# A change to a kernel

A Trainium2 kernel in raw Bass. Each change is traced through the code before it is run; then its result is given, and at the end why.

## The inputs

From the reference program:

~~~python
kernel_name = 'mk_xattn_ffn_d1_seqx_r8_48dec6'
~~~

The reference program's inputs, by name, type and shape:

~~~text
x: float32 [64, 64, 128]
ctx_1024: float32 [64, 64, 128]
L0_xattn_Wq: float32 [128, 128]
L0_xattn_bq: float32 [128]
L0_xattn_Wk: float32 [128, 128]
L0_xattn_bk: float32 [128]
L0_xattn_Wv: float32 [128, 128]
L0_xattn_bv: float32 [128]
L0_xattn_Wo: float32 [128, 128]
L0_xattn_bo: float32 [128]
L0_ffn_gate_w: float32 [8, 128]
L0_ffn_w1: float32 [8, 128, 448]
L0_ffn_w2: float32 [8, 448, 128]
L0_ffn_w3: float32 [8, 128, 448]
~~~

## The kernel

This version passes the check below. Parts that the changes do not touch are left out, as marked.

~~~python
from contextlib import ExitStack
import numpy as np
import concourse.bass as bass
from concourse import mybir
ALU = mybir.AluOpType
ACT = mybir.ActivationFunctionType
F32 = mybir.dt.float32
F32R = mybir.dt.float32r
X = mybir.AxisListType.X
SEQS, SEQ, D = 64, 64, 128
HEADS = 16
HEAD = D // HEADS
EXPERTS, TOPK, FFN = 8, 2, 448
CAP = int(SEQ * TOPK / EXPERTS * 1.25)
EPS = 1e-5
P = 128
TOKENS = SEQS * SEQ
TILES = TOKENS // P
MACROS = TILES // 4
UNITS = TILES // 2
MT = 4 * P
GROUPS = 2
GH = HEADS // GROUPS
PAIRS = GH // 2
SLOTS = EXPERTS * CAP
HALF = SLOTS // 2
ESLOTS = SEQS * CAP
PARTS = 4
PS = ESLOTS // PARTS
CHUNKS = 4
LAST = CHUNKS - 1
REST = FFN - LAST * P
assert 2 * REST == P
EARLY = dict(wk=D, wv=D, bk=1, bq=1, ident=P)
LATE = dict(wq=D, wo=D, bv=1, bo=D, gate=EXPERTS, tri=P, headmask=GH, place=CAP, rank=EXPERTS)
def constants():
    p = np.arange(P)
    return dict(
        ident=np.eye(P, dtype=np.float32),
        tri=((p[:, None] // SEQ == p[None, :] // SEQ) & (p[:, None] <= p[None, :])).astype(np.float32),
        headmask=((p[:, None] % (GH * HEAD)) // HEAD == np.arange(GH)[None, :]).astype(np.float32),
        place=np.tile(np.arange(1, CAP + 1, dtype=np.float32), (P, 1)),
        rank=np.tile(np.arange(EXPERTS, 0, -1, dtype=np.float32), (P, 1)),
    )
def used(eng, semaphore, count):
    if not isinstance(count, int) or count > 0:
        eng.wait_ge(semaphore, count)
def steps(eng, n, stages, drain=None):
    depth = max(lag for lag, _ in stages)
    head = (depth + 3) // 2
    def slot(pair, u):
        for lag, stage in stages:
            parity = (u - lag) % 2
            half = pair + (u - lag - parity) // 2
            if isinstance(pair, int) and not 0 <= 2 * half + parity < n:
                continue
            stage(half, parity)
    for pair in range(min(head, n // 2)):
        slot(pair, 0)
        slot(pair, 1)
    if head < n // 2:
        with eng.Fori(head, n // 2) as pair:
            slot(pair, 0)
            slot(pair, 1)
    for t in range(n, n + depth):
        slot(t // 2, t % 2)
        if drain:
            drain(t - n)
def build(nc, x, ctx_t, early, late, w13, w2, out):
    with ExitStack() as stack:
        sem_names = {}
        def sem(name):
            sem_names[name] = stack.enter_context(nc.semaphore(name))
            return sem_names[name]
        ARENA = 212000
        arena = -(-nc.sbuf_base // 64) * 64
        stack.enter_context(nc.sbuf_tensor("arena", [P, ARENA], mybir.dt.uint8, align_bytes=64))
        top = {}
        def place(region, name, shape, dtype=F32):
            at = top.get(region, region)
            size = 4 * int(np.prod(shape[1:]))
            top[region] = at + size
            assert at + size <= ARENA, (name, at + size - ARENA)
            at += -at % 32
            top[region] = at + size
            return nc.alloc_sbuf_tensor_at(name, shape, dtype, offset=arena + at)
        A = 0
        q_all = place(A, "q_all", [P, TOKENS])
        k_all = place(A, "k_all", [P, TOKENS])
        v_all = place(A, "v_all", [P, TILES, D])
        x_all = place(A, "x_all", [P, TILES, D])
        A2 = 1
        top[A2] = 0
# ... lines 94 to 101 left out
        top[A4] = 0
        h_all = place(A4, "h_all", [P, TILES, D])
        ht_ring = place(A4, "ht_ring", [P, 2, MT])
        logits = place(A4, "logits", [P, TILES, EXPERTS])
        rt = [place(A4, f"route_{i}", [P, TILES, EXPERTS]) for i in range(8)]
        rs = [place(A4, f"route_s{i}", [P, TILES]) for i in range(6)]
        B = 81920
        x1_all = place(B, "x1_all", [P, TILES, D])
        C = B + 16384
        comb_t = place(C, "comb_t", [P, 2, TOKENS])
# ... lines 112 to 119 left out
        DD = C + 32768
# ... lines 121 to 124 left out
        ctx_ring = place(D1, "ctx_ring", [P, 2, MT])
        xn_ring = place(D1, "xn_ring", [P, 2, 4, D])
        xnt_ring = place(D1, "xnt_ring", [P, 2, MT])
        bv_rows = place(D1, "bv_rows", [P, D])
# ... lines 129 to 134 left out
        W = DD + 32768
# ... lines 136 to 141 left out
        K = W + 33792
# ... lines 143 to 164 left out
        ident, wq_sb, wk_sb, wv_sb, wo_sb, gate_sb, bq_sb, bk_sb, bv_sb, bo_sb = (
            cv[n] for n in ("ident", "wq", "wk", "wv", "wo", "gate", "bq", "bk", "bv", "bo"))
        ps = stack.enter_context(nc.psum_tensor("ps", [P, 8, 512], F32))
# ... lines 168 to 176 left out
        s_bop = sem("bo_product")
        s_bo = sem("bo_ready")
# ... lines 179 to 183 left out
        s_xb = sem("residual_ready")
        s_xnt = sem("xnt_product")
        s_xntc = sem("xnt_ready")
        s_kp = sem("k_product")
        s_vp = sem("v_product")
        s_qp = sem("q_product")
        s_k = sem("k_ready")
        s_v = sem("v_ready")
        s_q = sem("q_ready")
# ... lines 193 to 206 left out
        s_pj = sem("out_product")
# ... lines 208 to 243 left out
        s_os = [sem(f"out_stored{u}") for u in range(2)]
        def apart(eng):
            eng.sem_inc(s_apart, 1)
        def slots_at(slots, tile):
            return slots[:, bass.ds(tile * 2 * SLOTS, 2 * SLOTS)]
        def expert_slots(slots, e, part):
            seqs = SEQS // PARTS
            return slots[:, :].rearrange("p (b s) -> p b s", b=SEQS)[
                :, part * seqs:(part + 1) * seqs, bass.ds(e * CAP, CAP)]
        UP, BOTH, DOWN = (0, LAST), 2 * LAST, 2 * LAST + 1
        LOWER, UPPER = slice(0, REST), slice(REST, P)
        block = stack.enter_context(nc.Block())
        @block.sync
        def _(sp):
            x_v = x.rearrange("(t p) d -> p t d", p=P)
            sp.dma_start(early_sb[:, :], early).then_inc(s_early, 16)
            def load_ctx(half, u):
                used(sp, s_vp, 2 * half + u - 1)
                sp.dma_start(ctx_ring[:, u, :], ctx_t[:, bass.ds((2 * half + u) * MT, MT)]).then_inc(s_ctx[u], 16)
            load_ctx(0, 0)
            sp.dma_start(x_all[:, 0:4, :], x_v[:, 0:4, :]).then_inc(s_x[0], 16)
            sp.dma_start(late_sb[:, :], late).then_inc(s_late, 16)
            load_ctx(0, 1)
            for m in range(1, MACROS):
                sp.dma_start(x_all[:, 4 * m:4 * m + 4, :], x_v[:, 4 * m:4 * m + 4, :]).then_inc(s_x[m], 16)
            with sp.Fori(1, MACROS // 2) as half:
                load_ctx(half, 0)
                load_ctx(half, 1)
            def load_weights(half, u):
                used(sp, s_wlo, 2 * (2 * half + u - 1))
                e = 2 * half + u
                sp.dma_start(w13_raw[:, u, :], w13[:, bass.ds(e * 2 * FFN, 2 * FFN)]).then_inc(s_w[u], 16)
                sp.dma_start(w2_raw[:, u, :, :], w2[:, bass.ds(e * CHUNKS, CHUNKS), :]).then_inc(s_w[u], 16)
            load_weights(0, 0)
            load_weights(0, 1)
# ... lines 279 to 282 left out
            def store(half, u):
                m = 2 * half + u
                sp.wait_ge(s_oc, m + 1)
                sp.dma_start(out_v[:, bass.ds(4 * m, 4), :], out_ring[:, u, :, :]).then_inc(s_os[u], 16)
            store(0, 0)
            store(0, 1)
            with sp.Fori(1, MACROS // 2) as half:
                store(half, 0)
                store(half, 1)
            for u in range(2):
                sp.wait_ge(s_os[u], 16 * MACROS // 2)
        @block.gpsimd
        def _(pool):
            g = nc.gpsimd
            g.memset(half_neg[:, :], -0.5).then_inc(s_hneg, 1)
            pool.wait_ge(s_hneg, 1)
            def inverse_std(n, u, taken, ve, done):
                pool.wait_ge(taken, 4 * (n + 1))
                apart(pool)
                g.tensor_scalar(var_eps[:, u, :], meanvar[:, u, :, 1], EPS, None, ALU.add).then_inc(ve, 1)
                pool.wait_ge(ve, n + 1)
                g.tensor_tensor(rstd[:, u, :], var_eps[:, u, :], half_neg[:, :], ALU.pow).then_inc(done, 1)
            def ln1(half, u):
                n = 2 * half + u
                used(pool, s_xn, 4 * (n - 1))
                inverse_std(n, u, s_mv, s_ve, s_rstd)
            def clear_diagonals():
                g.memset(q_diag[:, :, :, :], 0.0).then_inc(s_zero, 1)
                g.memset(v_diag[:, :, :, :, :, :], 0.0).then_inc(s_zero, 1)
                g.memset(onehot[:, :, :, :, :].bitcast(F32), 0.0).then_inc(s_zero, 1)
            def residual(half, u):
                m = 2 * half + u
                if isinstance(m, int) and m == 0:
                    pool.wait_ge(s_bo, 1)
                g.tensor_tensor(x1_all[:, bass.ds(4 * m, 4), :], x_all[:, bass.ds(4 * m, 4), :],
                                bo_sb.unsqueeze(1).to_broadcast([P, 4, D]), ALU.add).then_inc(s_xb, 1)
            ln1(0, 0)
            clear_diagonals()
            ln1(0, 1)
            residual(0, 0)
            residual(0, 1)
            with pool.Fori(1, MACROS // 2) as half:
                ln1(half, 0)
                ln1(half, 1)
                residual(half, 0)
                residual(half, 1)
            def spread_k(half, u):
                s = 2 * half + u
                if isinstance(s, int) and s == 0:
                    pool.wait_ge(s_k, MACROS)
                used(pool, s_sc, s - 1)
                g.tensor_tensor(k_diag[:, u, :, :, :],
                                k_all[:, bass.ds(s * P, P)].rearrange("p (b k) -> p b k", b=2).unsqueeze(2)
                                .to_broadcast([P, 2, GH, SEQ]),
                                cv["headmask"].unsqueeze(1).unsqueeze(3).to_broadcast([P, 2, GH, SEQ]),
                                ALU.mult).then_inc(s_kd, 1)
            def normalise(half, u):
                n = 2 * half + u
                pool.wait_ge(s_rd, n + 1)
                e = probs[:, u, :].rearrange("p (n k) -> p n k", k=SEQ)
                g.tensor_tensor(e, e, rden[:, u, :].unsqueeze(2).to_broadcast([P, 2 * GH, SEQ]),
                                ALU.mult).then_inc(s_pn, 1)
            def keep_meanvar(half, u):
                n = 2 * half + u
                pool.wait_ge(s_mvt, n + 1)
                apart(pool)
                g.tensor_copy(meanvar2[:, bass.ds(n, 1), :], meanvar[:, u, 0:1, :]).then_inc(s_mv2, 1)
            def ln2_rstd(m):
                tiles = slice(4 * m, 4 * m + 4)
                pool.wait_ge(s_mv2, 4 * (m + 1))
                g.tensor_scalar(rstd2[:, tiles], meanvar2[:, tiles, 1], EPS, None, ALU.add).then_inc(s_ve2, 1)
                pool.wait_ge(s_ve2, m + 1)
                g.tensor_tensor(rstd2[:, tiles], rstd2[:, tiles], half_neg[:, :], ALU.pow).then_inc(s_rstd2, 1)
            steps(pool, TILES, [(0, spread_k), (2, normalise), (8, keep_meanvar)], drain=ln2_rstd)
            def split_weights(half, u):
                e = 2 * half + u
                pool.wait_ge(s_w[u], 32 * (half + 1))
                used(pool, s_dn, PARTS * (e - 1))
                apart(pool)
                g.tensor_copy(w13_hi[:, u, :], w13_raw[:, u, :]).then_inc(s_whi, 1)
                g.tensor_copy(w2_hi[:, u, :, :], w2_raw[:, u, :, :]).then_inc(s_whi, 1)
                pool.wait_ge(s_whi, 2 * (e + 1))
                g.tensor_tensor(w13_lo[:, u, :], w13_raw[:, u, :], w13_hi[:, u, :],
                                ALU.subtract).then_inc(s_wlo, 1)
                g.tensor_tensor(w2_lo[:, u, :, :], w2_raw[:, u, :, :], w2_hi[:, u, :, :],
                                ALU.subtract).then_inc(s_wlo, 1)
            split_weights(0, 0)
            split_weights(0, 1)
            def weigh_onehot(half, u):
                n = 2 * half + u
                pool.wait_ge(s_oh, n + 1)
                used(pool, s_ctp, n - 1)
                for b in range(2):
                    rows = slice(b * SEQ, (b + 1) * SEQ)
                    g.tensor_tensor(
                        comb[rows, u, :, :].rearrange("p t (e c) -> p t e c", e=EXPERTS),
                        onehot[rows, u, :, b, :].rearrange("p t (e c) -> p t e c", e=EXPERTS).bitcast(F32),
                        prob[rows, bass.ds(2 * n, 2), :].unsqueeze(3).to_broadcast([SEQ, 2, EXPERTS, CAP]),
                        ALU.mult).then_inc(s_cb, 1)
                    pool.wait_ge(s_cb, 2 * n + b + 1)
            steps(pool, UNITS, [(0, weigh_onehot)])
            with pool.Fori(1, EXPERTS // 2) as half:
                split_weights(half, 0)
                split_weights(half, 1)
        @block.scalar
        def _(act):
            s = nc.scalar
            act.wait_ge(s_early, 16)
            def project_copies(half, u):
                m = 2 * half + u
                act.wait_ge(s_kp, m + 1)
                s.activation(k_all[:, bass.ds(m * MT, MT)], ps[:, 2, :], ACT.Identity,
                             bias=bk_sb).then_inc(s_k, 1)
                act.wait_ge(s_xnt, m + 1)
                used(act, s_qp, m - 1)
                s.copy(xnt_ring[:, u, :], ps[:, 0, :]).then_inc(s_xntc, 1)
                act.wait_ge(s_vp, m + 1)
                s.copy(v_all[:, bass.ds(4 * m, 4), :], ps[:, 3, :].rearrange("p (t d) -> p t d", t=4)
                       ).then_inc(s_v, 1)
            def q_copy(half, u):
                m = 2 * half + u
                act.wait_ge(s_qp, m + 1)
                s.activation(q_all[:, bass.ds(m * MT, MT)], ps[:, 1, :], ACT.Identity,
                             bias=bq_sb).then_inc(s_q, 1)
            steps(act, MACROS, [(0, project_copies), (1, q_copy)])
            def spread_q(half, u):
                n = 2 * half + u
                if isinstance(n, int) and n == 0:
                    act.wait_ge(s_zero, 2)
                    act.wait_ge(s_q, MACROS)
                    act.wait_ge(s_v, MACROS)
                used(act, s_sc, n - 1)
                for g in range(GROUPS):
                    rows = slice(g * SEQ, (g + 1) * SEQ)
                    ins = s.copy(q_diag[rows, u, :, g * SEQ:(g + 1) * SEQ],
                                 q_all[rows, bass.ds(n * P, P)].rearrange("p (b q) -> p b q", b=2))
                ins.then_inc(s_qd, 1)
            def spread_v(half, u):
                n = 2 * half + u
                used(act, s_av, n - 1)
                for b in range(2):
                    src = v_all[b * SEQ:(b + 1) * SEQ, bass.ds(n, 1), :].rearrange(
                        "p o (g c h d) -> p (o g) c h d", g=2 * GROUPS, c=2, h=2)
                    for h in range(2):
                        to = v_diag[h * SEQ:(h + 1) * SEQ, u, b, :, :, :].rearrange("p g c n -> p (g c n)")
                        to = to.rearrange("p (g x) -> p g x", x=64)
                        first = HEAD * h
                        for c in range(2):
                            ins = s.copy(to[:, :, 48 * c + first:48 * c + first + HEAD], src[:, :, c, h, :])
                ins.then_inc(s_vd, 1)
            def exponential(half, u):
                n = 2 * half + u
                act.wait_ge(s_sub, n + 1)
                s.activation(probs[:, u, :], probs[:, u, :], ACT.Exp, scale=HEAD ** -0.5).then_inc(s_exp, 1)
            def probs_copy(half, u):
                n = 2 * half + u
                act.wait_ge(s_pt, n + 1)
                used(act, s_av, n - 1)
                s.copy(probs_t[:, u, :].rearrange("p (b n) -> p b n", b=2), ps[:, 4:6, :]).then_inc(s_ptc, 1)
            def o_copy(half, u):
                n = 2 * half + u
                act.wait_ge(s_av, n + 1)
                used(act, s_pj, n - 1)
                s.copy(ot_ring[:, u, :], ps[:, 6 + u, 0:P]).then_inc(s_otc, 1)
            def h_turn_copy(half, u):
                m = 2 * half + u
                act.wait_ge(s_htp, m + 1)
                used(act, s_lgp, m - 1)
                s.copy(ht_ring[:, u, :], ps[:, u, :]).then_inc(s_ht, 1)
            def h_high(half, u):
                m = 2 * half + u
                act.wait_ge(s_h, 4 * (m + 1))
                s.copy(h_hi[:, bass.ds(4 * m, 4), :], h_all[:, bass.ds(4 * m, 4), :]).then_inc(s_hhi, 1)
            def logits_copy(half, u):
                m = 2 * half + u
                act.wait_ge(s_lgp, m + 1)
                s.copy(logits[:, bass.ds(4 * m, 4), :],
                       ps[:, 2 + u, 0:4 * EXPERTS].rearrange("p (t e) -> p t e", t=4)).then_inc(s_lg, 1)
            def ln2_slot(i):
                if i == 0:
                    act.wait_ge(s_kd, TILES)
                for lag, stage in ((4, logits_copy), (2, h_turn_copy), (1, h_high)):
                    if 0 <= i - lag < MACROS:
                        stage((i - lag) // 2, (i - lag) % 2)
            steps(act, TILES, [(4, probs_copy), (2, exponential), (5, o_copy), (0, spread_q), (3, spread_v)],
                  drain=ln2_slot)
            for i in range(5, MACROS + 4):
                ln2_slot(i)
            act.wait_ge(s_rt, 2)
            s.activation(rt[1][:, :, :], rt[0][:, :, :], ACT.Exp).then_inc(s_rexp, 1)
            def slots_copy(half, u):
                n = 2 * half + u
                for t in range(2):
                    act.wait_ge(s_g[t], n + 1)
                    s.copy(slots_at(slots_hi, 2 * n + t), ps[:, 4 * u + t, 0:2 * SLOTS]).then_inc(s_gc[t], 1)
            def comb_copy(half, u):
                n = 2 * half + u
                act.wait_ge(s_ctp, n + 1)
                s.copy(comb_t[0:HALF, :, bass.ds(n * 2 * P, 2 * P)].rearrange("p h (t n) -> p h t n", t=2),
                       ps[0:HALF, 4 * u:4 * u + 4, 3 * P:4 * P].rearrange("p (h t) n -> p h t n", h=2)
                       ).then_inc(s_ctc, 1)
            steps(act, UNITS, [(0, slots_copy), (1, comb_copy)])
            def high_part(tile, part, c):
                rows = UPPER if c == LAST else slice(0, P)
                act.wait_ge(s_gt, tile * CHUNKS + c + 1)
                if c == 0:
                    used(act, s_dn, tile - 1)
                s.copy(gated_hi[rows, part % 2, c, :], gated[rows, c % 2, :]).then_inc(s_ghi, 1)
            def expert(half, u):
                for part in range(PARTS):
                    tile = (2 * half + u) * PARTS + part
                    for c in range(CHUNKS):
# ... lines 495 to 497 left out
                        if c == LAST:
                            s.activation(silu[UPPER, c % 2, :], ps[LOWER, BOTH, 0:PS], ACT.Silu).then_inc(s_si, 1)
                        else:
                            s.activation(silu[:, c % 2, :], ps[:, UP[0] + c, 0:PS], ACT.Silu).then_inc(s_si, 1)
                        if c > 0:
                            high_part(tile, part, c - 1)
                        elif not isinstance(tile, int) or tile > 0:
                            high_part(tile - 1, (part - 1) % PARTS, LAST)
            expert(0, 0)
# ... lines 507 to 511 left out
            def slot_copy(half, u):
                m = 2 * half + u
                for bank in range(0, 4, 2):
                    act.wait_ge(s_st[bank], m + 1)
                    used(act, s_cm, m - 1)
                    s.copy(slot_rows[0:HALF, u, 4 * bank:4 * bank + 4, :],
                           ps[0:HALF, bank, :].rearrange("p (n d) -> p n d", n=4)).then_inc(s_sr[bank], 1)
            steps(act, MACROS, [(0, slot_copy)])
        @block.vector
        def _(dve):
            v = nc.vector
            def norm_stats(src, n, u, bn, mv):
                for t in range(4):
                    v.bn_stats(stats[:, u, t, :], src[:, bass.ds(4 * n + t, 1), :].rearrange("p t d -> p (t d)")
                               ).then_inc(bn, 1)
                dve.wait_ge(bn, 4 * (n + 1))
                apart(dve)
                for t in range(4):
                    v.bn_aggr(meanvar[:, u, t, :], stats[:, u, t, :]).then_inc(mv, 1)
            def ln1_stats(m):
                u = m % 2
                dve.wait_ge(s_x[m], 16)
                norm_stats(x_all, m, u, s_bn, s_mv)
            def ln1_apply(half, u):
                m = 2 * half + u
                dve.wait_ge(s_rstd, m + 1)
                used(dve, s_xnt, m - 1)
                for t in range(4):
                    v.tensor_scalar(xn_ring[:, u, t, :].unsqueeze(1), x_all[:, bass.ds(4 * m + t, 1), :],
                                    meanvar[:, u, t, 0:1], rstd[:, u, t:t + 1],
                                    ALU.subtract, ALU.mult).then_inc(s_xn, 1)
            for m in range(MACROS + 1):
                if m < MACROS:
                    used(dve, s_xn, 4 * (m - 1))
                    ln1_stats(m)
                if m == 0:
                    dve.wait_ge(s_late, 16)
                    v.tensor_scalar(bv_rows[:, :], cv["tri"], 0.0, bv_sb, ALU.mult, ALU.add).then_inc(s_bvr, 1)
                if m == 1:
                    dve.wait_ge(s_bop, 1)
                    v.tensor_tensor(bo_sb, ps[:, 7, 0:D], bo_sb, ALU.add).then_inc(s_bo, 1)
                if m >= 1:
                    ln1_apply((m - 1) // 2, (m - 1) % 2)
            NB = 2 * GH
            def head_scores(u):
                return ps[:, 2 * u:2 * u + 2, :].rearrange("p b (h k) -> p (b h) k", k=SEQ)
            def maximum(half, u):
                n = 2 * half + u
                dve.wait_ge(s_sc, n + 1)
                v.tensor_reduce(row_max[:, u, :], head_scores(u), X, ALU.max).then_inc(s_mx, 1)
            def shift(half, u):
                n = 2 * half + u
                dve.wait_ge(s_mx, n + 1)
                used(dve, s_pt, n - 1)
                v.tensor_tensor(probs[:, u, :].rearrange("p (n k) -> p n k", k=SEQ), head_scores(u),
                                row_max[:, u, :].unsqueeze(2).to_broadcast([P, NB, SEQ]),
                                ALU.subtract).then_inc(s_sub, 1)
            def denominator(half, u):
                n = 2 * half + u
                dve.wait_ge(s_exp, n + 1)
                v.tensor_reduce(row_sum[:, u, :], probs[:, u, :].rearrange("p (n k) -> p n k", k=SEQ), X,
                                ALU.add).then_inc(s_sum, 1)
                dve.wait_ge(s_sum, n + 1)
                used(dve, s_pn, n - 1)
                v.reciprocal(rden[:, u, :], row_sum[:, u, :]).then_inc(s_rd, 1)
            def add_residual(half, u):
                n = 2 * half + u
                if isinstance(n, int) and n == 0:
                    dve.wait_ge(s_xb, MACROS)
                dve.wait_ge(s_pj, n + 1)
                v.tensor_tensor(x1_all[:, bass.ds(n, 1), :], ps[:, 6 + u, P:P + D].unsqueeze(1),
                                x1_all[:, bass.ds(n, 1), :], ALU.add).then_inc(s_x1, 1)
            def ln2_stats(half, u):
                n = 2 * half + u
                dve.wait_ge(s_x1, n + 1)
                used(dve, s_mvt, n - 1)
                apart(dve)
                v.bn_stats(stats[:, u, 0, :], x1_all[:, bass.ds(n, 1), :].rearrange("p t d -> p (t d)")
                           ).then_inc(s_bn2, 1)
            def ln2_meanvar(half, u):
                n = 2 * half + u
                dve.wait_ge(s_bn2, n + 1)
                used(dve, s_mv2, n - 1)
                apart(dve)
                v.bn_aggr(meanvar[:, u, 0, :], stats[:, u, 0, :]).then_inc(s_mvt, 1)
            def ln2_apply(half, u):
                m = 2 * half + u
                if m == 0:
                    dve.wait_ge(s_qd, TILES)
                dve.wait_ge(s_rstd2, m + 1)
                for t in range(4):
                    tile = bass.ds(4 * m + t, 1)
                    v.tensor_scalar(h_all[:, tile, :], x1_all[:, tile, :],
                                    meanvar2[:, tile, 0], rstd2[:, tile],
                                    ALU.subtract, ALU.mult).then_inc(s_h, 1)
            def h_low(half, u):
                m = 2 * half + u
                dve.wait_ge(s_hhi, m + 1)
                v.tensor_tensor(h_lo[:, bass.ds(4 * m, 4), :], h_all[:, bass.ds(4 * m, 4), :],
                                h_hi[:, bass.ds(4 * m, 4), :].bitcast(F32), ALU.subtract).then_inc(s_hlo, 1)
            def ln2_slot(m):
                if m < MACROS:
                    ln2_apply(m // 2, m % 2)
                if m >= 2:
                    h_low((m - 2) // 2, m % 2)
# ... lines 617 to 620 left out
            done = [0]
            def then(ins):
                done[0] += 1
                ins.then_inc(s_rt, 1)
                dve.wait_ge(s_rt, done[0])
            def wide(a):
                return a[:, :].unsqueeze(2).to_broadcast([P, TILES, EXPERTS])
            rank = cv["rank"].unsqueeze(1).to_broadcast([P, TILES, EXPERTS])
            dve.wait_ge(s_lg, MACROS)
            then(v.tensor_reduce(rs[0][:, :], logits[:, :, :], X, ALU.max))
            then(v.tensor_tensor(rt[0][:, :, :], logits[:, :, :], wide(rs[0]), ALU.subtract))
# ... lines 632 to 635 left out
            def first_largest(values, largest, equal, weighted, best, chosen):
                then(v.tensor_reduce(largest[:, :], values[:, :, :], X, ALU.max))
                then(v.tensor_tensor(equal[:, :, :], values[:, :, :], wide(largest), ALU.is_equal))
                then(v.tensor_tensor(weighted[:, :, :], equal[:, :, :], rank, ALU.mult))
                then(v.tensor_reduce(best[:, :], weighted[:, :, :], X, ALU.max))
                then(v.tensor_tensor(chosen[:, :, :], weighted[:, :, :], wide(best), ALU.is_equal))
# ... lines 642 to 649 left out
            def one_hot(half, u):
# ... lines 651 to 656 left out
                for b in range(2):
                    rows = slice(b * SEQ, (b + 1) * SEQ)
                    ins = v.tensor_tensor(
# ... lines 660 to 662 left out
                        ALU.is_equal)
                ins.then_inc(s_oh, 1)
            def slots_copy(half, u):
                n = 2 * half + u
                for t in range(2):
                    dve.wait_ge(s_g[2 + t], n + 1)
                    v.tensor_copy(slots_at(slots_lo, 2 * n + t), ps[:, 4 * u + 2 + t, 0:2 * SLOTS]
                                  ).then_inc(s_gc[2 + t], 1)
            steps(dve, UNITS, [(0, one_hot), (1, slots_copy)])
            def expert_out_copy(tile, e, part):
                dve.wait_ge(s_dn, tile + 1)
                v.tensor_copy(expert_slots(expert_out, e, part),
                              ps[:, DOWN, 0:PS].rearrange("p (b c) -> p b c", c=CAP)).then_inc(s_eo, 1)
            def low_part(tile, part, c):
                dve.wait_ge(s_ghi, tile * CHUNKS + c + 1)
                if c == 0:
                    used(dve, s_dn, tile - 1)
                rows, low = (UPPER, gated_hi[LOWER, part % 2, c, :]) if c == LAST else \
                    (slice(0, P), gated_lo[:, part % 2, c, :])
                v.tensor_tensor(low, gated[rows, c % 2, :], gated_hi[rows, part % 2, c, :].bitcast(F32),
                                ALU.subtract).then_inc(s_glo, 1)
            def expert(half, u):
                e = 2 * half + u
                for part in range(PARTS):
                    tile = e * PARTS + part
                    for c in range(CHUNKS):
# ... lines 689 to 693 left out
                        used(dve, s_glo, q - 1)
                        rows, bank = (UPPER, BOTH) if c == LAST else (slice(0, P), UP[1] + c)
                        v.tensor_tensor(gated[rows, c % 2, :], ps[rows, bank, 0:PS], silu[rows, c % 2, :],
                                        ALU.mult).then_inc(s_gt, 1)
                        if c > 0:
                            low_part(tile, part, c - 1)
                        elif not isinstance(tile, int) or tile > 0:
                            low_part(tile - 1, (part - 1) % PARTS, LAST)
                    if not isinstance(tile, int) or tile > 0:
                        expert_out_copy(tile - 1, e if part else e - 1, (part - 1) % PARTS)
            for i in range(4):
                dve.wait_ge(s_g[i], UNITS)
# ... lines 706 to 712 left out
            def slot_copy(half, u):
                m = 2 * half + u
                for bank in range(1, 4, 2):
                    dve.wait_ge(s_st[bank], m + 1)
                    used(dve, s_cm, m - 1)
                    v.tensor_copy(slot_rows[0:HALF, u, 4 * bank:4 * bank + 4, :],
                                  ps[0:HALF, bank, :].rearrange("p (n d) -> p n d", n=4)).then_inc(s_sr[bank], 1)
            def add_experts(half, u):
                m = 2 * half + u
                dve.wait_ge(s_cm, m + 1)
                used(dve, s_os[u], 16 * half)
                v.tensor_tensor(out_ring[:, u, :, :], ps[:, 4 + u, :].rearrange("p (t d) -> p t d", t=4),
                                x1_all[:, bass.ds(4 * m, 4), :], ALU.add).then_inc(s_oc, 1)
            steps(dve, MACROS, [(0, slot_copy), (1, add_experts)])
        @block.tensor
        def _(pe):
            mm = nc.tensor.matmul
            turn = nc.tensor.transpose
            pe.wait_ge(s_early, 16)
            def project(half, u):
                m = 2 * half + u
                pe.wait_ge(s_ctx[u], 16 * (half + 1))
                used(pe, s_k, m)
                mm(ps[:, 2, :], wk_sb, ctx_ring[:, u, :], start=True, stop=True).then_inc(s_kp, 1)
                used(pe, s_v, m)
                for t in range(4):
                    ins = mm(ps[:, 3, t * D:(t + 1) * D], ctx_ring[:, u, t * P:(t + 1) * P], wv_sb,
                             start=True, stop=True)
                ins.then_inc(s_vp, 1)
                if isinstance(m, int) and m == 0:
                    pe.wait_ge(s_bvr, 1)
                    mm(ps[:, 7, 0:D], bv_rows[:, :], wo_sb, start=True, stop=True).then_inc(s_bop, 1)
                pe.wait_ge(s_xn, 4 * (m + 1))
                used(pe, s_xntc, m)
                for t in range(4):
                    ins = turn(ps[:, 0, t * P:(t + 1) * P], xn_ring[:, u, t, :], ident)
                ins.then_inc(s_xnt, 1)
            def project_q(half, u):
                m = 2 * half + u
                pe.wait_ge(s_xntc, m + 1)
                used(pe, s_q, m)
                mm(ps[:, 1, :], wq_sb, xnt_ring[:, u, :], start=True, stop=True).then_inc(s_qp, 1)
            steps(pe, MACROS, [(0, project), (1, project_q)])
            def scores(half, u):
                n = 2 * half + u
                if isinstance(n, int) and n == 0:
                    pe.wait_ge(s_q, MACROS)
                    pe.wait_ge(s_v, MACROS)
                pe.wait_ge(s_qd, n + 1)
                pe.wait_ge(s_kd, n + 1)
                used(pe, s_sub, n - 1)
                for b in range(2):
                    ins = mm(ps[:, 2 * u + b, :], q_diag[:, u, b, :], k_diag[:, u, b, :, :], start=True, stop=True)
                ins.then_inc(s_sc, 1)
            def turn_probs(half, u):
                n = 2 * half + u
                pe.wait_ge(s_pn, n + 1)
                used(pe, s_ptc, n)
                for i in range(2 * PAIRS):
                    ins = turn(ps[:, 4 + i // 4, (i % 4) * P:(i % 4 + 1) * P], probs[:, u, i * P:(i + 1) * P], ident)
                ins.then_inc(s_pt, 1)
            def weigh(half, u):
                n = 2 * half + u
                pe.wait_ge(s_vd, n + 1)
                pe.wait_ge(s_ptc, n + 1)
                used(pe, s_x1, n - 1)
                for b in range(2):
                    for g in range(GROUPS):
                        for c in range(PAIRS):
                            rows = 32 * (2 * g + c // 2)
                            src = (b * PAIRS + c) * P + g * SEQ
                            ins = mm(ps[rows:rows + 32, 6 + u, b * SEQ:(b + 1) * SEQ], v_diag[:, u, b, g, c, :],
                                     probs_t[:, u, src:src + SEQ], start=(c % 2 == 0), stop=(c % 2 == 1))
                ins.then_inc(s_av, 1)
            def out_product(half, u):
                n = 2 * half + u
                pe.wait_ge(s_otc, n + 1)
                mm(ps[:, 6 + u, P:P + D], ot_ring[:, u, :], wo_sb, start=True, stop=True).then_inc(s_pj, 1)
            def h_turn(m):
                if m == 0:
                    pe.wait_ge(s_sub, TILES)
                pe.wait_ge(s_h, 4 * (m + 1))
                used(pe, s_ht, m - 1)
                for t in range(4):
                    ins = turn(ps[:, m % 2, t * P:(t + 1) * P], h_all[:, 4 * m + t, :], ident)
                ins.then_inc(s_htp, 1)
            def route(m):
                pe.wait_ge(s_ht, m + 1)
                used(pe, s_lg, m - 1)
                for t in range(4):
                    ins = mm(ps[:, 2 + m % 2, t * EXPERTS:(t + 1) * EXPERTS], ht_ring[:, m % 2, t * P:(t + 1) * P],
                             gate_sb, start=True, stop=True)
                ins.then_inc(s_lgp, 1)
            def ln2_slot(m):
                if m < MACROS:
                    h_turn(m)
                if m >= 2:
                    route(m - 2)
            steps(pe, TILES, [(0, scores), (2, turn_probs), (3, weigh), (4, out_product)], drain=ln2_slot)
            for m in range(4, MACROS + 2):
                ln2_slot(m)
            pe.wait_ge(s_rt, 17)
            mm(ps[:, 5, 0:TILES * EXPERTS], cv["tri"], rt[7][:, :, :], start=True, stop=True).then_inc(s_pos, 1)
            def gather(n, lo):
                u = n % 2
                if lo == 0:
                    pe.wait_ge(s_oh, n + 1)
                if n == 0:
                    pe.wait_ge(s_hlo if lo else s_hhi, MACROS)
                part = h_lo if lo else h_hi
                for t in range(2):
                    used(pe, s_gc[2 * lo + t], n - 1)
                if lo == 0:
                    used(pe, s_ctc, n - 1)
                for t in range(2):
                    mm(ps[:, 4 * u + 2 * lo + t, 0:2 * SLOTS], part[:, 2 * n + t, :], onehot[:, u, t, :, :],
                       start=True, stop=True).then_inc(s_g[2 * lo + t], 1)
            def turn_comb(n):
                u = n % 2
                pe.wait_ge(s_cb, 2 * (n + 1))
                for i in range(4):
                    pe.wait_ge(s_gc[i], n + 1)
                for h in range(2):
                    for t in range(2):
                        ins = turn(ps[0:HALF, 4 * u + 2 * h + t, 3 * P:4 * P],
                                   comb[:, u, t, h * HALF:(h + 1) * HALF], ident)
                ins.then_inc(s_ctp, 1)
            for n in range(UNITS + 1):
                if n < UNITS:
# ... lines 842 to 846 left out
            def up(tile, e, part, u):
                hi, lo = expert_slots(slots_hi, e, part), expert_slots(slots_lo, e, part)
                def products(bank, first, done):
                    to, cols = ps[:, bank, 0:PS], slice(first, first + P)
                    mm(to, w13_lo[:, u, cols], hi, start=True, stop=False)
                    mm(to, w13_hi[:, u, cols], lo, start=False, stop=False)
                    mm(to, w13_hi[:, u, cols], hi, start=False, stop=True).then_inc(done, 1)
                for c in range(LAST):
                    used(pe, s_si, (tile - 1) * CHUNKS + c + 1)
# ... lines 856 to 860 left out
            def down(tile, part, u):
                used(pe, s_eo, tile)
                bank, u2 = ps[:, DOWN, 0:PS], part % 2
                for c in range(LAST):
                    pe.wait_ge(s_ghi, tile * CHUNKS + c + 1)
                    mm(bank, w2_lo[:, u, c, :], gated_hi[:, u2, c, :], start=(c == 0), stop=False)
                    mm(bank, w2_hi[:, u, c, :], gated_hi[:, u2, c, :], start=False, stop=False)
                    pe.wait_ge(s_glo, tile * CHUNKS + c + 1)
# ... lines 869 to 871 left out
                pe.wait_ge(s_glo, (tile + 1) * CHUNKS)
                mm(bank, w2_hi[:, u, LAST, :], gated_hi[:, u2, LAST, :], start=False, stop=True).then_inc(s_dn, 1)
            def expert(half, u):
                e = 2 * half + u
                pe.wait_ge(s_wlo, 2 * (e + 1))
                for part in range(PARTS):
                    tile = e * PARTS + part
                    up(tile, e, part, u)
                    if not isinstance(tile, int) or tile > 0:
                        down(tile - 1, (part - 1) % PARTS, u if part else 1 - u)
# ... lines 882 to 890 left out
            def turn_slots(m):
                for bank in range(4):
                    used(pe, s_sr[bank], m)
                    for i in range(4):
                        ins = turn(ps[0:HALF, bank, i * D:(i + 1) * D],
                                   expert_out[:, (16 * m + 4 * bank + i) * HALF:(16 * m + 4 * bank + i + 1) * HALF], ident)
                    ins.then_inc(s_st[bank], 1)
            def combine(m):
                used(pe, s_oc, m - 1)
                for b in range(8):
                    if b % 2 == 0:
                        pe.wait_ge(s_sr[b // 2], m + 1)
                    rows = slice(b % 2 * SEQ, (b % 2 + 1) * SEQ)
                    for h in range(2):
                        ins = mm(ps[rows, 4 + m % 2, b // 2 * D:(b // 2 + 1) * D],
                                 comb_t[0:HALF, h, m * MT + b * SEQ:m * MT + (b + 1) * SEQ],
                                 slot_rows[0:HALF, m % 2, 2 * b + h, :], start=(h == 0), stop=(h == 1))
                ins.then_inc(s_cm, 1)
            pe.wait_ge(s_eo, EXPERTS * PARTS)
            for m in range(MACROS + 1):
# ... lines 911 to 914 left out
def kernel(**inputs):
# ... lines 916 to 919 left out
    def laid(name):
        return _np.asarray(inputs[name])
# ... lines 922 to 927 left out
    def packed(columns):
        return _np.ascontiguousarray(_np.concatenate([small[n] for n in columns], axis=1))
# ... lines 930 to 941 left out
    args = [nc.dram_tensor(f"in_{n}", a.shape, _mybir.dt.from_np(a.dtype), kind="ExternalInput").ap()
            for n, a in arrays.items()]
    out = nc.dram_tensor("out", (TOKENS, D), _mybir.dt.float32, kind="ExternalOutput").ap()
# ... lines 945 to 948 left out
~~~

## The check

Each version is built for the chip and then run in the instruction-level simulator with its race detector on. The run must end, and the outputs must be finite and agree with the reference within bounds. A version can fail by a data race, a semaphore race, a deadlock, NaN or inf, wrong values, a read of memory that it has not written, or a refusal by the build. The simulator fills memory that was never written with NaN and refuses most reads of bytes that still belong to an earlier tile.

## Change 1, to the kernel above

~~~diff
--- before.py
+++ after.py
@@ -19,6 +19,7 @@
 MACROS = TILES // 4
 UNITS = TILES // 2
 MT = 4 * P
+LED = MACROS - 2
 GROUPS = 2
 GH = HEADS // GROUPS
 PAIRS = GH // 2
@@ -45,7 +46,7 @@
 def used(eng, semaphore, count):
     if not isinstance(count, int) or count > 0:
         eng.wait_ge(semaphore, count)
-def steps(eng, n, stages, drain=None):
+def steps(eng, n, stages, lead=None, drain=None):
     depth = max(lag for lag, _ in stages)
     head = (depth + 3) // 2
     def slot(pair, u):
@@ -56,8 +57,10 @@
                 continue
             stage(half, parity)
     for pair in range(min(head, n // 2)):
-        slot(pair, 0)
-        slot(pair, 1)
+        for u in range(2):
+            if lead:
+                lead(2 * pair + u)
+            slot(pair, u)
     if head < n // 2:
         with eng.Fori(head, n // 2) as pair:
             slot(pair, 0)
@@ -312,24 +315,22 @@
                 g.memset(onehot[:, :, :, :, :].bitcast(F32), 0.0).then_inc(s_zero, 1)
             def residual(half, u):
                 m = 2 * half + u
-                if isinstance(m, int) and m == 0:
+                if isinstance(half, int):
                     pool.wait_ge(s_bo, 1)
                 g.tensor_tensor(x1_all[:, bass.ds(4 * m, 4), :], x_all[:, bass.ds(4 * m, 4), :],
                                 bo_sb.unsqueeze(1).to_broadcast([P, 4, D]), ALU.add).then_inc(s_xb, 1)
             ln1(0, 0)
             clear_diagonals()
             ln1(0, 1)
-            residual(0, 0)
-            residual(0, 1)
             with pool.Fori(1, MACROS // 2) as half:
+                residual(half - 1, 0)
+                residual(half - 1, 1)
                 ln1(half, 0)
                 ln1(half, 1)
-                residual(half, 0)
-                residual(half, 1)
             def spread_k(half, u):
                 s = 2 * half + u
-                if isinstance(s, int) and s == 0:
-                    pool.wait_ge(s_k, MACROS)
+                if isinstance(s, int) and s % 4 == 0:
+                    pool.wait_ge(s_k, 1 if s == 0 else MACROS)
                 used(pool, s_sc, s - 1)
                 g.tensor_tensor(k_diag[:, u, :, :, :],
                                 k_all[:, bass.ds(s * P, P)].rearrange("p (b k) -> p b k", b=2).unsqueeze(2)
@@ -353,7 +354,10 @@
                 g.tensor_scalar(rstd2[:, tiles], meanvar2[:, tiles, 1], EPS, None, ALU.add).then_inc(s_ve2, 1)
                 pool.wait_ge(s_ve2, m + 1)
                 g.tensor_tensor(rstd2[:, tiles], rstd2[:, tiles], half_neg[:, :], ALU.pow).then_inc(s_rstd2, 1)
-            steps(pool, TILES, [(0, spread_k), (2, normalise), (8, keep_meanvar)], drain=ln2_rstd)
+            def last_residuals(t):
+                if 2 <= t < 4:
+                    residual(MACROS // 2 - 1, t - 2)
+            steps(pool, TILES, [(0, spread_k), (2, normalise), (8, keep_meanvar)], lead=last_residuals, drain=ln2_rstd)
             def split_weights(half, u):
                 e = 2 * half + u
                 pool.wait_ge(s_w[u], 32 * (half + 1))
@@ -391,26 +395,32 @@
             def project_copies(half, u):
                 m = 2 * half + u
                 act.wait_ge(s_kp, m + 1)
-                s.activation(k_all[:, bass.ds(m * MT, MT)], ps[:, 2, :], ACT.Identity,
+                s.activation(k_all[:, bass.ds(m * MT, MT)], ps[:, 6, :], ACT.Identity,
                              bias=bk_sb).then_inc(s_k, 1)
                 act.wait_ge(s_xnt, m + 1)
                 used(act, s_qp, m - 1)
-                s.copy(xnt_ring[:, u, :], ps[:, 0, :]).then_inc(s_xntc, 1)
+                s.copy(xnt_ring[:, u, :], ps[:, 4, :]).then_inc(s_xntc, 1)
                 act.wait_ge(s_vp, m + 1)
-                s.copy(v_all[:, bass.ds(4 * m, 4), :], ps[:, 3, :].rearrange("p (t d) -> p t d", t=4)
+                s.copy(v_all[:, bass.ds(4 * m, 4), :], ps[:, 7, :].rearrange("p (t d) -> p t d", t=4)
                        ).then_inc(s_v, 1)
             def q_copy(half, u):
                 m = 2 * half + u
                 act.wait_ge(s_qp, m + 1)
-                s.activation(q_all[:, bass.ds(m * MT, MT)], ps[:, 1, :], ACT.Identity,
+                s.activation(q_all[:, bass.ds(m * MT, MT)], ps[:, 5, :], ACT.Identity,
                              bias=bq_sb).then_inc(s_q, 1)
-            steps(act, MACROS, [(0, project_copies), (1, q_copy)])
+            def project_slot(t):
+                if t < MACROS:
+                    project_copies(t // 2, t % 2)
+                if 1 <= t <= MACROS:
+                    q_copy((t - 1) // 2, (t - 1) % 2)
+            for t in range(LED):
+                project_slot(t)
             def spread_q(half, u):
                 n = 2 * half + u
                 if isinstance(n, int) and n == 0:
                     act.wait_ge(s_zero, 2)
-                    act.wait_ge(s_q, MACROS)
-                    act.wait_ge(s_v, MACROS)
+                if isinstance(n, int) and n % 4 == 0:
+                    act.wait_ge(s_q, 1 if n == 0 else MACROS)
                 used(act, s_sc, n - 1)
                 for g in range(GROUPS):
                     rows = slice(g * SEQ, (g + 1) * SEQ)
@@ -419,6 +429,8 @@
                 ins.then_inc(s_qd, 1)
             def spread_v(half, u):
                 n = 2 * half + u
+                if isinstance(n, int) and n % 4 == 0:
+                    act.wait_ge(s_v, 1 if n == 0 else MACROS)
                 used(act, s_av, n - 1)
                 for b in range(2):
                     src = v_all[b * SEQ:(b + 1) * SEQ, bass.ds(n, 1), :].rearrange(
@@ -465,7 +477,7 @@
                     if 0 <= i - lag < MACROS:
                         stage((i - lag) // 2, (i - lag) % 2)
             steps(act, TILES, [(4, probs_copy), (2, exponential), (5, o_copy), (0, spread_q), (3, spread_v)],
-                  drain=ln2_slot)
+                  lead=lambda t: project_slot(LED + t - 1) if t else None, drain=ln2_slot)
             for i in range(5, MACROS + 4):
                 ln2_slot(i)
             act.wait_ge(s_rt, 2)
@@ -549,7 +561,7 @@
                     v.tensor_scalar(bv_rows[:, :], cv["tri"], 0.0, bv_sb, ALU.mult, ALU.add).then_inc(s_bvr, 1)
                 if m == 1:
                     dve.wait_ge(s_bop, 1)
-                    v.tensor_tensor(bo_sb, ps[:, 7, 0:D], bo_sb, ALU.add).then_inc(s_bo, 1)
+                    v.tensor_tensor(bo_sb, ps[:, 0, 0:D], bo_sb, ALU.add).then_inc(s_bo, 1)
                 if m >= 1:
                     ln1_apply((m - 1) // 2, (m - 1) % 2)
             NB = 2 * GH
@@ -733,31 +745,36 @@
                 m = 2 * half + u
                 pe.wait_ge(s_ctx[u], 16 * (half + 1))
                 used(pe, s_k, m)
-                mm(ps[:, 2, :], wk_sb, ctx_ring[:, u, :], start=True, stop=True).then_inc(s_kp, 1)
+                mm(ps[:, 6, :], wk_sb, ctx_ring[:, u, :], start=True, stop=True).then_inc(s_kp, 1)
                 used(pe, s_v, m)
                 for t in range(4):
-                    ins = mm(ps[:, 3, t * D:(t + 1) * D], ctx_ring[:, u, t * P:(t + 1) * P], wv_sb,
+                    ins = mm(ps[:, 7, t * D:(t + 1) * D], ctx_ring[:, u, t * P:(t + 1) * P], wv_sb,
                              start=True, stop=True)
                 ins.then_inc(s_vp, 1)
                 if isinstance(m, int) and m == 0:
                     pe.wait_ge(s_bvr, 1)
-                    mm(ps[:, 7, 0:D], bv_rows[:, :], wo_sb, start=True, stop=True).then_inc(s_bop, 1)
+                    mm(ps[:, 0, 0:D], bv_rows[:, :], wo_sb, start=True, stop=True).then_inc(s_bop, 1)
                 pe.wait_ge(s_xn, 4 * (m + 1))
                 used(pe, s_xntc, m)
                 for t in range(4):
-                    ins = turn(ps[:, 0, t * P:(t + 1) * P], xn_ring[:, u, t, :], ident)
+                    ins = turn(ps[:, 4, t * P:(t + 1) * P], xn_ring[:, u, t, :], ident)
                 ins.then_inc(s_xnt, 1)
             def project_q(half, u):
                 m = 2 * half + u
                 pe.wait_ge(s_xntc, m + 1)
                 used(pe, s_q, m)
-                mm(ps[:, 1, :], wq_sb, xnt_ring[:, u, :], start=True, stop=True).then_inc(s_qp, 1)
-            steps(pe, MACROS, [(0, project), (1, project_q)])
+                mm(ps[:, 5, :], wq_sb, xnt_ring[:, u, :], start=True, stop=True).then_inc(s_qp, 1)
+            def project_slot(t):
+                if t < MACROS:
+                    project(t // 2, t % 2)
+                if 1 <= t <= MACROS:
+                    project_q((t - 1) // 2, (t - 1) % 2)
+            for t in range(LED):
+                project_slot(t)
             def scores(half, u):
                 n = 2 * half + u
                 if isinstance(n, int) and n == 0:
-                    pe.wait_ge(s_q, MACROS)
-                    pe.wait_ge(s_v, MACROS)
+                    pe.wait_ge(s_bo, 1)
                 pe.wait_ge(s_qd, n + 1)
                 pe.wait_ge(s_kd, n + 1)
                 used(pe, s_sub, n - 1)
@@ -766,6 +783,9 @@
                 ins.then_inc(s_sc, 1)
             def turn_probs(half, u):
                 n = 2 * half + u
+                if isinstance(n, int) and n == 0:
+                    pe.wait_ge(s_xntc, MACROS)
+                    pe.wait_ge(s_q, MACROS)
                 pe.wait_ge(s_pn, n + 1)
                 used(pe, s_ptc, n)
                 for i in range(2 * PAIRS):
@@ -773,6 +793,9 @@
                 ins.then_inc(s_pt, 1)
             def weigh(half, u):
                 n = 2 * half + u
+                if isinstance(n, int) and n == 0:
+                    pe.wait_ge(s_k, MACROS)
+                    pe.wait_ge(s_v, MACROS)
                 pe.wait_ge(s_vd, n + 1)
                 pe.wait_ge(s_ptc, n + 1)
                 used(pe, s_x1, n - 1)
@@ -808,7 +831,8 @@
                     h_turn(m)
                 if m >= 2:
                     route(m - 2)
-            steps(pe, TILES, [(0, scores), (2, turn_probs), (3, weigh), (4, out_product)], drain=ln2_slot)
+            steps(pe, TILES, [(0, scores), (2, turn_probs), (3, weigh), (4, out_product)],
+                  lead=lambda t: project_slot(LED + t), drain=ln2_slot)
             for m in range(4, MACROS + 2):
                 ln2_slot(m)
             pe.wait_ge(s_rt, 17)
~~~

### Trace

1. The hunks, in order. SEQS=SEQ=64, so TOKENS=4096, TILES=32, MACROS=8, UNITS=16.
 - `LED = MACROS - 2` = 6, and `steps` gains `lead`, called before each slot of the integer prologue only.
 - Pool `residual`: the guard for `s_bo` becomes `isinstance(half, int)`. Macros 0 to 5 move into the `Fori`, macros 6 and 7 into `last_residuals`. Touches `x1_all`, `x_all`, `bo_sb`, `s_bo`, `s_xb`.
 - Pool `spread_k`: `s_k` waits of 1 at s=0 and 8 at s=4.
 - ScalarE: PSUM banks 2, 0, 3, 1 become 6, 4, 7, 5. Projection slots 0 to 5 run ahead and the rest run in `lead`. `s_q` and `s_v` waits are split.
 - VectorE: the bias product is read from bank 0 instead of bank 7.
 - TensorE: same bank moves, `project_slot`, new waits in `scores`, `turn_probs` and `weigh`.

2. Does `lead` cover every projection slot exactly once? TensorE lags are 0, 2, 3, 4: depth 4, head 3, so t=0..5. `project_slot(6+t)` gives project 6 with q 5, project 7 with q 6, then q 7; later calls do nothing. ScalarE depth is 5, head 4, t=0..7, with `project_slot(LED + t - 1) if t else None`: copies 6 with q_copy 5 at t=1, copies 7 with q_copy 6 at t=2, q_copy 7 at t=3. Pool depth is 8, head 5, t=0..9, and `if 2 <= t < 4` yields residual(3,0) and residual(3,1), macros 6 and 7. Each index occurs once.

3. Could the interleaving deadlock? TensorE project 6 needs `s_xn` 28 and, from `used(pe, s_xntc, m)`, 6 earlier copies. ScalarE finished copies 0 to 5 before its slot 0. VectorE `ln1_apply` of macro 7 needs `s_xnt` 6, given by project 5. `scores(0)` needs `s_qd` 1, from `spread_q(0)`, which waits `s_zero` 2 and `s_q` 1. TensorE's project 7 needs `s_k` 7, supplied by ScalarE at t=1 before `spread_q(1)`. `turn_probs(0)`, in TensorE slot 2, waits `s_q` 8. TensorE issued q 7 in the lead of that slot, and ScalarE's q_copy 7 sits in its t=3 lead, which precedes every stage of slot 3. ScalarE slot 2 holds `exponential(0)`, which needs `s_sub` 1, and that needs only `scores(0)`. No cycle appears.

4. Are the partial waits on projections sufficient? Tiles 0 to 3 belong to macro 0 (512 columns each macro). `spread_q` reads tile 4 after `act.wait_ge(s_q, 1 if n == 0 else MACROS)` with value 8. `spread_k` and `spread_v` do the same with `s_k` and `s_v`. Index 4 falls at slot 4 for q and k, and at slot 7 for v (lag 3), all inside the integer prologues of Pool (10 slots) and ScalarE (8 slots). The reads are ordered.

5. Do the new PSUM banks collide? Early attention scores use banks 0 to 3, while projections remain in 4 to 7. Bank 0 held the bias product; `scores(0)` now has `pe.wait_ge(s_bo, 1)`, after VectorE's read of `ps[:, 0, 0:D]`. Banks 4 and 5 get `turn_probs(0)` after `s_xntc` 8 and `s_q` 8, so ScalarE's reads of both are over. Bank 6 gets `weigh(0)` after `s_k` 8 and `s_v` 8; `weigh(1)`, which writes bank 7, and `out_product` follow on the same queue. The Trainium skill asks that accesses by different engines to one bank and quadrant be semaphore-guarded, and these four waits do that.

6. Is the residual still ordered after the bias it adds? The writer of `bo_sb` is VectorE at m=1: `dve.wait_ge(s_bop, 1)` then `v.tensor_tensor(bo_sb, ps[:, 0, 0:D], bo_sb, ALU.add).then_inc(s_bo, 1)`. The reader on Pool is `bo_sb.unsqueeze(1).to_broadcast([P, 4, D])`. Before the change, `residual(0, 0)` was called with integers and waited `s_bo`. Now macros 0 to 5 are reached as `residual(half - 1, 0)` and `residual(half - 1, 1)` inside `with pool.Fori(1, MACROS // 2) as half`.

7. Is `half - 1` an int there? `steps` and `used` test `isinstance(pair, int)` and `not isinstance(count, int)` to separate the unrolled parts from the `Fori` body, so the loop variable is symbolic, and so is `half - 1`. `if isinstance(half, int): pool.wait_ge(s_bo, 1)` therefore emits nothing in the loop. Only residual(3,0) and residual(3,1) wait, in Pool slots 2 and 3, after macros 0 to 5 have already been added.

8. Does another wait imply `s_bo` at the first trip, half=1? Pool's earlier sequence is `ln1(0, 0)` (`s_mv` 4, `s_ve` 1), the memsets, then `ln1(0, 1)` (`s_mv` 8, `s_ve` 2). `used(pool, s_xn, 4 * (n - 1))` is -4 and 0, so no wait. `s_mv` 8 comes from the macro 1 `bn_aggr` in `ln1_stats(1)`, which VectorE issues before the `if m == 1:` bias addition. At that point VectorE may still be held at `s_bop`, which needs TensorE's project(0) as far as the product of `bv_rows`. The `apart` increments wait for nothing on Pool's side. So nothing orders the Pool read of `bo_sb` in residual(0,0) and residual(0,1) against the VectorE write.

9. Is the middle trip covered? At half=2, `ln1(1, 0)` has waited `s_xn` 4 (n=2) and `ln1(1, 1)` `s_xn` 8. `s_xn` increments come from `ln1_apply`, which follows the bias addition on VectorE's queue, so these later residuals are at least issued after it. The first two stay exposed.

10. Other reads of the moved residuals: `x_all` for macros 0 and 1 is ordered through `s_mv` 8, since VectorE waited `s_x[m]`. Macros 6 and 7 follow `ln1(3, 1)`. `add_residual(0)` waits `s_xb` 8, all incremented by Pool slot 3. Some region placements are left out, so aliasing of the input rings with attention buffers cannot be judged.

11. Weighing: banks, partial waits and progress hold. The lost `s_bo` wait leaves two accesses to `bo_sb` on two engines with no order on any schedule; the values may come out right or wrong, but the race detector meets the unordered pair first. The forecast is a data race on `bo_sb` between VectorE's addition and Pool's first residual.

Verdict before the run: it fails with a data race (chance of passing: 6 in 100).

### Result

The version failed with a data race.

~~~text
RaceCondition: Single-core race (core 0)
READ(late_sb_100) without proper synchronization with prior op WRITE(late_sb_100) which is DVE instruction #18, but this READ is only synchronized with DVE instructions through #17.
Prior Instruction I-1749 : DVE TensorTensor wait:S[bo_product]>=1 out=[dt.float32@late_sb_100_set+257:[[557, 128], [1, 128]]] in=[dt.float32@ps_set:[[4096, 128], [1, 128]], dt.float32@late_sb_100_set+257:[[557, 128], [1, 128]]] op=AluOpType.add  update:S[bo_ready]++1
Current Instruction I-261 :  PL TensorTensor out=[dt.float32@x1_all_75_set:R[Pool_tmp_274][[4096, 128], [1, 512]]] in=[dt.float32@x_all_52_set:R[Pool_tmp_272][[4096, 128], [1, 512]], dt.float32@late_sb_100_set+257:[[557, 128], [0, 4], [1, 128]]] op=AluOpType.add  update:S[residual_ready]++1
~~~

## Trying a fix

Steps 6 to 8 found this: I-261 is Pool's first looped residual reading `late_sb_100` at 257 (`bo_sb`), and I-1749 is DVE instruction #18, the addition that increments `bo_ready`. Pool is ordered only through #17. One `s_bo` wait before the loop covers every trip.

~~~diff
--- before.py
+++ after.py
@@ -323,4 +323,5 @@
             clear_diagonals()
             ln1(0, 1)
+            pool.wait_ge(s_bo, 1)
             with pool.Fori(1, MACROS // 2) as half:
                 residual(half - 1, 0)
~~~

Pool waits for VectorE's addition before any residual, and `s_bo` reaches 1 once. No cycle arises: the addition needs TensorE's bias product and VectorE's own earlier work, and Pool has by then issued both first `ln1` calls. The later guarded waits are redundant. The remaining risk is a hidden overlap between projection rings and attention buffers in left-out placements, now that `scores(0)` precedes projection 7. Chance of passing: 86 in 100.

The patched version passed the check.

The pass confirms that the wait before the `Fori` orders all looped residuals and adds no deadlock; the patched version was not run on a chip. The patch cures the fault and keeps the interleaving. It gives up only Pool's freedom to start the first residuals before the bias addition, which was the fault. The feared overlap of rings and attention buffers did not show. The check asked for no other change.

## Why change 1 failed

A wait guarded by `isinstance(half, int)` is emitted only for a Python integer, so a body called from a `Fori` with `half - 1` has none. The Trainium skill's page "Trainium Architecture — The Big Picture" gives the other half of the rule: engines run in parallel and order only through semaphores. The old kernel was protected by the integer call `residual(0, 0)`, which waited before its loop. On a chip the read could take the old bias; not run.

The trace in hindsight. The forecast was right, for the right cause. Steps 6 to 8 decided it and hold. Step 9's limit to the first trip also holds: `ln1(1, 0)` waits for `s_xn` 4, and those increments come from `ln1_apply`, which follows the addition on VectorE's queue.

Step 5 says "these four waits" where it names five semaphores (`s_bo`, `s_xntc`, `s_q`, `s_k`, `s_v`). Step 3 says that `s_sub` 1 needs only `scores(0)`. VectorE must also have finished its `ln1` loop, whose last apply waits for `s_rstd` 8 and `s_xnt` 6; neither depends on attention, so the absence of a cycle stands. In the simulator the patched version met no deadlock and no race over the moved banks or the partial waits. Step 10's doubt about aliasing in left-out placements is answered only as far as the check goes.

To carry over. When work moves from unrolled calls into a `Fori`, check every wait guarded by `isinstance(..., int)`: with a symbolic index it is not emitted, so find which remaining wait covers each trip, the first included.
